# A change to a kernel

A Trainium2 kernel in raw Bass. Each change is traced through the code before it is run; then its result is given, and at the end why.

## The inputs

From the reference program:

~~~python
kernel_name = 'mk_vit_tower_cls_d1_tok_img1024_r4_9cdd1b'
~~~

The reference program's inputs, by name, type and shape:

~~~text
x: float32 [64, 3, 96, 96]
cls_tok: float32 [1, 1, 256]
L0_tok_pixel_masks: float32 [4, 1, 168, 168]
L0_tok_conv_w: float32 [256, 3, 14, 14]
L0_tok_class_emb: float32 [256]
L0_tok_la_ln_q_g: float32 [256]
L0_tok_la_ln_q_b: float32 [256]
L0_tok_la_wq: float32 [256, 256]
L0_tok_la_ln_kv_g: float32 [256]
L0_tok_la_ln_kv_b: float32 [256]
L0_tok_la_wkv: float32 [256, 512]
L0_tok_la_proj_w: float32 [256, 256]
L0_tok_la_proj_b: float32 [256]
L0_tok_ga_ln_q_g: float32 [256]
L0_tok_ga_ln_q_b: float32 [256]
L0_tok_ga_wq: float32 [256, 256]
L0_tok_ga_ln_kv_g: float32 [256]
L0_tok_ga_ln_kv_b: float32 [256]
L0_tok_ga_wkv: float32 [256, 512]
L0_tok_ga_proj_w: float32 [256, 256]
L0_tok_ga_proj_b: float32 [256]
L0_tok_mod_w: float32 [256, 256]
L0_tok_mod_b: float32 [256]
L0_attn_Wq: float32 [256, 128]
L0_attn_Wk: float32 [256, 32]
L0_attn_Wv: float32 [256, 64]
L0_attn_Wp: float32 [256, 256]
L0_attn_bp: float32 [256]
L0_ffn_gate_w: float32 [256, 8]
L0_ffn_gate_up_w: float32 [8, 256, 1024]
L0_ffn_down_w: float32 [8, 512, 256]
~~~

## The kernel

This version passes the check below. Parts that the changes do not touch are left out, as marked.

~~~python
from contextlib import ExitStack
import numpy as np
import concourse.bass as bass
import concourse.mybir as mybir
from concourse.alu_op_type import AluOpType as ALU
F32 = mybir.dt.float32
F32R = mybir.dt.float32r
ACT = mybir.ActivationFunctionType
AX = mybir.AxisListType
P = 128
B = 64
PATCH, GRID = 14, 6
KC = 3 * PATCH * PATCH
KCH = [(k * P, min(P, KC - k * P)) for k in range(-(-KC // P))]
C = 256
CC = C // P
NW = 9
TILES = 2 * NW
GT = 3
GROUPS = TILES // GT
HL, DL = 8, 32
T = 6
H, DQ, DV, KG = 16, 8, 16, 4
HS = H // 2
QW, KW, VW = H * DQ, KG * DQ, KG * DV
E, F = 8, 512
FQ = F // P
RT = 3
ROWS = RT * P
EPS = 1e-5
HI, LO = 0, 1
PRODUCTS = [(HI, HI), (HI, LO), (LO, HI)]
COL_TILES = (2, 0, 1)
FIRST = B - 2
# ... lines 35 to 40 stand in the diff
BLOCKS = [(0, 3), (3, 5), (5, 6)]
PAIR_AT = [0]
for _i0, _i1 in BLOCKS:
    PAIR_AT.append(PAIR_AT[-1] + (_i1 - _i0) * _i1)
PAIRS = PAIR_AT[-1]
ATT = 8
CTX_ORDER = (1, 2, 0, 5, 3, 4)
QKV = {"qkv_cls": (4, (0,)), "qkv0": (7, (1, 2)), "qkv1": (3, (3, 4)), "qkv_pool": (4, (5,))}
def columns(items):
    at, out = 0, {}
    for name, width in items:
        out[name] = (at, width)
        at += width
    return out, at
TOK_W, TOK_N = columns([
    ("wkv", CC * 2 * C), ("wq", CC * C), ("kv_g", CC), ("kv_b", CC), ("q_g", CC), ("q_b", CC),
    ("gq_g", CC), ("gq_b", CC), ("gkv_g", CC), ("gkv_b", CC), ("proj", CC * C), ("gwq", CC * C),
    ("gwkT", CC * C), ("gwv", CC * C), ("gproj", CC * C), ("mod", CC * C)])
ATT_W, ATT_N = columns([("qkv", CC * (QW + KW + VW)), ("wp", CC * C), ("gate", CC * E)])
CON_W, CON_N = columns([("ident", P), ("alibi", PAIRS * HS), ("headmask", CC * HL), ("expand", C),
                        ("earlier", E * E), ("later", E * E)])
BIAS_W, BIAS_N = columns([("proj_b", C), ("mod_b", C), ("bp", C)])
# ... lines 63 to 68 left out
FILLS = [
    [f"conv{i}" for i in range(0, TILES, 2)] + ["agg0", "agg1", "lo0", "lo1", "in0", "in1", "in2", "wp1"],
    [f"conv{i}" for i in range(1, TILES, 2)] + ["proj0", "proj1", "mod1", "in0", "in1", "in2"],
# ... lines 72 to 78 left out
SPLIT_N = max(2 * 2 * len(KCH) * GT * P + 2 * len(KCH) * C + 2 * 2 * CC * GT * P + 2 * CC * 2 * C,
              FQ * 2 * FFN_A + 2 * 2 * FQ * FFN_B + 2 * 2 * FQ * ROWS + 2 * CC * ROWS)
def tower_kernel(nc, xa, xb, conv_w, tok_w, att_w, consts, biases, rows, ffn_w, out):
    ctx = ExitStack()
    with ctx:
        def sb(name, shape, dt=F32):
            return ctx.enter_context(nc.sbuf_tensor(name, shape, dt))
        def sem(name):
            return ctx.enter_context(nc.semaphore(name))
# ... lines 88 to 92 left out
        bias = sb("bias", [P, BIAS_N])
        base = sb("base", [P, C])
        gpb = sb("gpb", [P, C])
        crow = sb("crow", [2, C])
# ... lines 97 to 126 left out
        gm = sb("gm", [HL, B])
        gsum = sb("gsum", [HL, B])
        grec = sb("grec", [HL, B])
# ... lines 130 to 143 left out
        def carve(space, *shapes):
            at, views = 0, []
            for shape in shapes:
# ... lines 147 to 149 left out
                views.append(v if len(shape) == 1 else v.rearrange(f"p ({' '.join(names)}) -> p {' '.join(names)}", **dict(zip(names, shape))))
# ... lines 151 to 155 left out
        x_raw, cw_raw = carve(raw[:, :], (2, len(KCH), GT * P), (len(KCH), C))
# ... lines 157 to 159 left out
        xs, cws, lns, wkvs = carve(split[:, :], (2, 2, len(KCH) * GT * P), (2, len(KCH), C),
                                   (2, 2, CC * GT * P), (2, CC * 2 * C))
        aws, bws, hids, ms = carve(split[:, :], (FQ, 2, FFN_A), (2, 2, FQ * FFN_B), (2, 2 * FQ, ROWS), (2, CC, ROWS))
        (hT,) = carve(tok[:, 0:CC * 3 * C], (CC, T, 2, B))
        (qk,) = carve(vprod[:, :, :].rearrange("p n c -> p (n c)"), (PAIRS, HS * DQ))
        pv_at = [i * (i + 1) // 2 for i in range(T + 1)]
        pv, gatt = carve(window[:, :], (pv_at[T], HS * DV), (4, B))
        inn, hb, acc, midn, ctxT, h = carve(pe_rows[:, :, :, :].rearrange("p w n c -> p (w n c)"),
                                            (RT, C), (RT, C), (RT, C), (RT, C), (2, T, B), (RT, C))
        q6, k6, v6, s6, s6b, s6c, p6, ctx5, gsub = carve(
            kv_rows[:, 1:3, :, :].rearrange("p w n c -> p (w n c)"), (T, HS * DQ), (T, 2, KW), (T, 2, VW),
            *[(PAIRS, HS)] * 4, (HS * DV,), (4, B))
        gvT, gprod, ge, gt, ge2, gt2, both, gexp = carve(keys.rearrange("p n c -> p (n c)"),
                                                   (CC, 2 * P), (CC, 2 * P), *[(RT, E, E)] * 5, (4, B))
        sg, hidf = carve(normed[:, :, :, :].rearrange("p s j c -> p (s j c)"), (2, NCOL), (2, NCOL))
        bank = [ctx.enter_context(nc.psum_tensor(f"bank{i}", [P, 512], F32)) for i in range(8)]
# ... lines 176 to 181 left out
        gproj, mod = w_tok("gproj", 1), w_tok("mod", 1)
        def w_att(name):
            a, n = ATT_W[name]
            return att[:, a:a + n].rearrange("p (c n) -> p c n", c=CC)
        wqkv, wp, gate = w_att("qkv"), w_att("wp"), w_att("gate")
        def const(name):
            a, n = CON_W[name]
            return con[:, a:a + n]
        ident = const("ident")
        def brow(name):
            a, n = BIAS_W[name]
            return bias[:, a:a + n]
        filled = [sem(f"filled{i}") for i in range(8)]
        drained = [sem(f"drained{i}") for i in range(8)]
        cw_hi, cw_split, wkv_hi, wkv_split = sem("cw_hi"), sem("cw_split"), sem("wkv_hi"), sem("wkv_split")
        x_hi, x_split = sem("x_hi"), sem("x_split")
        ln_full, ln_hi, ln_split = sem("ln_full"), sem("ln_hi"), sem("ln_split")
# ... lines 199 to 204 stand in the diff
        init_done = sem("init_done")
        stats_done, moments_done, veps_done = sem("stats_done"), sem("moments_done"), sem("veps_done")
        rstd_done, normed_done = sem("rstd_done"), sem("normed_done")
        redb_done = sem("redb_done")
        x0_hi, x0_split = sem("x0_hi"), sem("x0_split")
        x_lo_step = sem("x_lo_step")
        x_split_pool = sem("x_split_pool")
        sum_step = sem("sum_step")
        vprod_step = sem("vprod_step")
        third_done = sem("third_done")
        pool_values, dve_values = sem("pool_values"), sem("dve_values")
        soft_step = sem("soft_step")
        exp_done = sem("exp_done")
        cls_step = sem("cls_step")
        gexp_done, gstep = sem("gexp_done"), sem("gstep")
        tok_cols = sem("tok_cols")
        base_done, hb_done = sem("base_done"), sem("hb_done")
        att_step, aexp_done, ctx_done = sem("att_step"), sem("aexp_done"), sem("ctx_done")
        route_step, rexp_done = sem("route_step"), sem("rexp_done")
        gate_ready, up_ready, silu_done, hid_done = sem("gate_ready"), sem("up_ready"), sem("silu_done"), sem("hid_done")
        down_done, acc_done, out_done = sem("down_done"), sem("acc_done"), sem("out_done")
# ... lines 226 to 229 left out
        def wait_full(eng, b, name):
            eng.wait_ge(filled[b], FILLS[b].index(name) + 1)
        def wait_copied(eng, b, name):
            eng.wait_ge(drained[b], FILLS[b].index(name) + 1)
        def wait_split(eng, g):
            if g == 0:
                eng.wait_ge(x0_split, GT)
# ... lines 237 to 242 left out
        def spread(ap, axis, n):
# ... lines 244 to 246 left out
            return ap.broadcast_to(shape)
        def value_product(eng, wt, k):
            ns = slice(GT * k, GT * (k + 1))
# ... lines 250 to 254 left out
        def token_values(eng, i):
            (k, i0, i1), = [(k, *ends) for k, ends in enumerate(BLOCKS) if ends[0] <= i < ends[1]]
# ... lines 257 to 262 left out
        def _(sp):
            sp.dma_start(cw_raw[:, 0:4, :], conv_w[0:4 * P, :].rearrange("(k p) c -> p k c", p=P)).then_inc(cw_in, 16)
            sp.dma_start(cw_raw[0:KCH[4][1], 4, :], conv_w[4 * P:KC, :]).then_inc(cw_in, 16)
            for g in range(1, GROUPS):
                if g >= 2:
                    wait_split(sp, g - 2)
                sp.dma_start(x_raw[:, g % 2, 0:4, :], xa[g].rearrange("p (k n) -> p k n", k=4)).then_inc(x_in[g], 16)
                sp.dma_start(x_raw[0:KCH[4][1], g % 2, 4, :], xb[g]).then_inc(x_in[g], 16)
                if g == 1:
                    sp.dma_start(con[:, :], consts).then_inc(con_in, 16)
# ... lines 273 to 278 left out
            sp.wait_ge(cw_split, 1)
# ... lines 280 to 286 left out
            for j in range(2):
                sp.wait_ge(acc_done, RT * E + j + 1)
                for half, t in enumerate(TOKENS[j]):
                    sp.dma_start(out[:, t, :], acc[half * B:(half + 1) * B, j, :]).then_inc(out_done, 16)
            sp.wait_ge(acc_done, RT * E + RT)
            sp.dma_start(out[:, 0, :].unsqueeze(0), spread(acc[B - 1:B, 2, :], 1, B)).then_inc(out_done, 16)
            sp.dma_start(out[:, T - 1, :], acc[B:P, 2, :]).then_inc(out_done, 16)
            sp.wait_ge(out_done, 2 * RT * 16)
        @block.tensor
        def _(pe):
            def conv(i):
                b = i % 2
                g, j = divmod(i, GT)
                if g == 0:
                    pe.wait_ge(x0_split, j + 1)
                else:
                    wait_split(pe, g)
                wait_free(pe, b, f"conv{i}")
                for k, (_, n) in enumerate(KCH):
                    for m, (px, pw) in enumerate(PRODUCTS):
                        a = (k * GT + j) * P
# ... lines 308 to 313 stand in the diff
                    mm = pe.transpose(bank[b][:, n * P:(n + 1) * P], piece, ident)
                mm.then_inc(filled[b], 1)
            def turn_group(g):
                wait_normed(pe, f"conv{g}")
                for c in range(CC):
                    turn(2 + c, f"turn{g}", [normed[:, g % 2, j, c * P:(c + 1) * P] for j in range(GT)])
            def two_chunk(b, name, lhs, rhs):
                wait_free(pe, b, name)
                for c in range(CC):
                    mm = pe.matmul(bank[b][:, 0:C], lhs[:, c, :], rhs[:, c, :], start=(c == 0), stop=(c == CC - 1))
                mm.then_inc(filled[b], 1)
            def window_query_turn(wt):
                wait_normed(pe, f"red{wt}")
                turn(2, f"redT{wt}", [rednorm[:, wt, c * P:(c + 1) * P] for c in range(CC)])
            def window_query(wt):
                wait_copied(pe, 2, f"redT{wt}")
                two_chunk(3, f"q{wt}", redT, wq)
            def keys_values(i):
# ... lines 332 to 335 left out
                for c in range(CC):
                    for m, (px, pw) in enumerate(PRODUCTS):
                        a, aw = (c * GT + j) * P, 2 * c * C
                        mm = pe.matmul(bank[b][:, :], lns[:, g % 2, px, a:a + P], wkvs[:, pw, aw:aw + 2 * C],
                                       start=(c == 0 and m == 0), stop=(c == CC - 1 and m == 2))
                mm.then_inc(filled[b], 1)
            def class_column():
                wait_normed(pe, "class")
                wait_free(pe, 3, "clsT")
                for c in range(CC):
                    mm = pe.transpose(bank[3][:, 2 * c:2 * c + 2], crow[0:2, c * P:(c + 1) * P], ident[0:2, 0:2])
                mm.then_inc(filled[3], 1)
            def class_query():
                pe.wait_ge(cls_step, 1)
                wait_free(pe, 3, "gq")
                for m in range(CC):
                    for c in range(CC):
                        mm = pe.matmul(bank[3][:, m:m + 1], gwq[:, c, m * P:(m + 1) * P], clsT[:, c:c + 1],
                                       start=(c == 0), stop=(c == CC - 1))
                mm.then_inc(filled[3], 1)
            def class_keys():
                pe.wait_ge(cls_step, 2)
                wait_free(pe, 3, "u")
                for m in range(CC):
                    for c in range(CC):
                        mm = pe.matmul(bank[3][:, m * HL:(m + 1) * HL], gwkT[:, c, m * P:(m + 1) * P], gqblk[:, c, :],
                                       start=(c == 0), stop=(c == CC - 1))
                mm.then_inc(filled[3], 1)
            def tail_agg(wt, pieces):
                wait_free(pe, 0, f"agg{wt}")
                pe.wait_ge(vprod_step, VSTEPS + (VSTEPS + 2) * wt)
                for c in range(CC):
                    for n in range(pieces):
                        mm = pe.matmul(bank[0][:, c * P:(c + 1) * P], vprod[:, n, c * P:(c + 1) * P], ident,
                                       start=(n == 0), stop=(n == pieces - 1))
                mm.then_inc(filled[0], 1)
            def tail_proj(wt):
                wait_copied(pe, 0, f"agg{wt}")
                two_chunk(1, f"proj{wt}", aggT, proj)
            def tail_lo(wt):
                wait_copied(pe, 1, f"proj{wt}")
                turn(0, f"lo{wt}", [lo[:, wt, c * P:(c + 1) * P] for c in range(CC)])
            def tail_mod(wt):
                wait_copied(pe, 0, f"lo{wt}")
                two_chunk(MOD_BANK[wt], f"mod{wt}", loT, mod)
            def tail_pool(wt):
                wait_normed(pe, f"pool{wt}")
                turn(2, f"poolT{wt}", [poolnorm[:, wt, c * P:(c + 1) * P] for c in range(CC)])
            def conv_group(g):
                for i in range(GT * g, GT * (g + 1)):
                    conv(i)
# ... lines 387 to 394 stand in the diff
            conv_group(2)
            turn_group(1)
            pe.wait_ge(wkv_split, 1)
            keys_values_group(0)
            class_column()
            conv_group(3)
            turn_group(2)
            keys_values_group(1)
            pe.wait_ge(tok_in, 16)
            class_query()
            conv(GT * 4)
            conv(GT * 4 + 1)
            window_query_turn(0)
            conv(GT * 4 + 2)
            window_query(0)
            turn_group(3)
            keys_values_group(2)
            class_keys()
            conv_group(5)
# ... lines 414 to 426 left out
            def qkv(name, part=None):
# ... lines 428 to 430 left out
                for n, t in enumerate(tokens):
                    if part in (None, n):
                        for c in range(CC):
                            mm = pe.matmul(bank[b][:, n * w:(n + 1) * w], hT[:, c, t, :, :].rearrange("p s b -> p (s b)"),
                                           wqkv[:, c, :], start=(c == 0), stop=(c == CC - 1))
                if part in (None, len(tokens) - 1):
                    mm.then_inc(filled[b], 1)
            def tile_qkv(j, name, part=None):
                for c in range(CC):
                    wait_copied(pe, c, f"in{j}")
                qkv(name, part)
            def turn_context(k, b):
                i0, i1 = BLOCKS[k]
                wait_free(pe, b, f"ctx{k}")
                for n, t in enumerate([t for t in CTX_ORDER if i0 <= t < i1]):
                    for j in range(t + 1):
                        mm = pe.matmul(bank[b][:, n * P:(n + 1) * P], pv[:, pv_at[t] + j, :], ident, start=(j == 0), stop=(j == t))
                mm.then_inc(filled[b], 1)
            def out_proj(j, b, copied):
                for cb, name in copied:
                    wait_copied(pe, cb, name)
                wait_free(pe, b, f"wp{j}")
                n = CTX_ORDER.index(TOKENS[j][0])
                for half in range(2):
                    mm = pe.matmul(bank[b][:, 0:C], ctxT[:, half, n:n + 2, :].rearrange("p t b -> p (t b)"), wp[:, half, :],
                                   start=(half == 0), stop=(half == 1))
                mm.then_inc(filled[b], 1)
            def turn_mid(j, b):
                wait_normed(pe, f"mid{j}")
                turn(b, f"mid{j}", [midn[:, j, c * P:(c + 1) * P] for c in range(CC)])
            def router(j, b):
                wait_copied(pe, b, f"mid{j}")
                n = COL_TILES.index(j)
                for c in range(CC):
                    for m, (px, pw) in enumerate(PRODUCTS):
                        mm = pe.matmul(bank[4][:, j * E:(j + 1) * E], ms[:, px, c, n * P:(n + 1) * P], gsplit[:, pw, c, :],
                                       start=(c == 0 and m == 0), stop=(c == CC - 1 and m == 2))
                return mm
# ... lines 469 to 485 left out
            for c in range(CC):
                mm = pe.matmul(bank[5][0:HL, 0:2 * P], u[:, c, :], poolT[:, c, :], start=(c == 0), stop=(c == CC - 1))
            mm.then_inc(filled[5], 1)
# ... lines 489 to 491 left out
            for m in range(CC):
                for c in range(CC):
                    mm = pe.matmul(bank[4][:, m * 2 * P:(m + 1) * 2 * P], gwv[:, c, m * P:(m + 1) * P], poolT[:, c, :],
                                   start=(c == 0), stop=(c == CC - 1))
            mm.then_inc(filled[4], 1)
            pe.wait_ge(gstep, 4)
            wait_free(pe, 6, "grep")
            a, _ = CON_W["expand"]
            for m in range(CC):
                mm = pe.matmul(bank[6][:, m * 2 * P:(m + 1) * 2 * P], con[0:HL, a + m * P:a + (m + 1) * P],
                               gatt[0:HL, :, :].rearrange("h w b -> h (w b)"), start=True, stop=True)
            mm.then_inc(filled[6], 1)
            tile_qkv(1, "qkv1")
            pe.wait_ge(gstep, 5)
            two_chunk(7, "gproj", gaggT, gproj)
            turn_in(2)
            tile_qkv(2, "qkv_pool")
            pe.wait_ge(pool_values, BLOCKS[0][1])
            turn_context(0, 5)
            out_proj(0, 2, [(5, "ctx0")])
            pe.wait_ge(pool_values, BLOCKS[0][1] + 1)
            pe.wait_ge(dve_values, 1)
            turn_context(1, 6)
            out_proj(1, 0, [(6, "ctx1")])
            pe.wait_ge(ctx_done, 1)
            turn(5, "ctx2", [ctx5])
# ... lines 518 to 528 stand in the diff
                if not (isinstance(n, int) and n < 2):
                    pe.wait_ge(silu_done, n - 1)
                    pe.wait_ge(hid_done, n - 1)
                for half, b, ready in ((0, q % 2, gate_ready), (1, 5 + q % 2, up_ready)):
                    for c in range(CC):
                        for m, (pw, px) in enumerate(PRODUCTS):
                            a = (half * CC + c) * P
                            mm = pe.matmul(bank[b][:, 0:NCOL], aws[:, q, pw, a:a + P], ms[:, px, c, FIRST:ROWS],
                                           start=(c == 0 and m == 0), stop=(c == CC - 1 and m == 2))
                    mm.then_inc(ready, 1)
            def down(s, e):
                pe.wait_ge(b_split, FQ * (e + 1))
                pe.wait_ge(acc_done, RT * (e + 1))
                for j, b in ((0, 7), (1, 7), (2, 4)):
                    a = COL_TILES.index(j) * P
                    for q in range(FQ):
                        if j == 0:
                            pe.wait_ge(hid_split, FQ * e + q + 1)
                        for m, (px, pw) in enumerate(PRODUCTS):
                            mm = pe.matmul(bank[b][:, (j % 2) * C:(j % 2 + 1) * C], hids[:, px, s * FQ + q, a:a + P],
                                           bws[:, s, pw, q * C:(q + 1) * C],
                                           start=(q == 0 and m == 0), stop=(q == FQ - 1 and m == 2))
                mm.then_inc(down_done, 1)
            def expert_pair(pair, last):
                for s in range(2):
                    e = 2 * pair + s
                    for q in range(2, FQ):
                        gate_up(q, FQ * e + q)
                    if not (last and s == 1):
                        for q in range(2):
                            gate_up(q, FQ * (e + 1) + q)
                    down(s, e)
            for b in (0, 1, 5, 6):
                pe.wait_ge(drained[b], len(FILLS[b]))
            pe.wait_ge(hid_zero, 1)
            gate_up(0, 0)
            gate_up(1, 1)
            for b in (4, 7):
                pe.wait_ge(drained[b], len(FILLS[b]))
            with pe.Fori(0, E // 2 - 1) as pair:
                expert_pair(pair, False)
# ... lines 570 to 591 stand in the diff
                        act.copy(dst[0:KCH[4][1], 4, cols], x_raw[0:KCH[4][1], 0, 4, cols]).then_inc(x0_hi, 1)
                    return
                if g >= 2:
                    i = GT * (g - 1) - 1
                    wait_full(act, i % 2, f"conv{i}")
                n = 4 * GT * P
                rest = KCH[4][1]
                act.copy(xs[:, g % 2, HI, 0:n], x_raw[:, g % 2, 0:4, :].rearrange("p k n -> p (k n)"))
                act.copy(xs[0:rest, g % 2, HI, n:], x_raw[0:rest, g % 2, 4, :]).then_inc(x_hi, 1)
            def turned(g):
                if g >= 1:
                    act.wait_ge(ln_split, g)
                if g >= 2:
                    i = GT * (g - 1) - 1
                    wait_full(act, 4 + i % KV_BANKS, f"kv{i}")
                for c in range(CC):
                    wait_full(act, 2 + c, f"turn{g}")
                    affine(lnf[:, c, :], bank[2 + c][:, 0:GT * P], "kv_g", "kv_b", c).then_inc(ln_full, 1)
                    affine(lns[:, g % 2, HI, c * GT * P:(c + 1) * GT * P], bank[2 + c][:, 0:GT * P],
# ... lines 611 to 622 left out
                    wait_full(act, b, f"kv{i}")
                    if i >= NW:
                        act.wait_ge(soft_step, 2 * ((i - NW) // GT + 1))
                    act.copy(kv_rows[:, 0:wt + 2:wt + 1, n, :], bank[b][:, :].rearrange("p (k c) -> p k c", k=2)).then_inc(drained[b], 1)
            def conv_copies(g):
                for i in range(GT * g, GT * (g + 1)):
                    conv_copy(i)
            def copy_pair(name, dst):
                wait_full(act, 0, name)
                act.copy(dst[:, :, :].rearrange("p c n -> p (c n)"), bank[0][:, 0:2 * P]).then_inc(drained[0], 1)
            def window_exp(wt):
                act.wait_ge(soft_step, SOFT * wt + 8)
                act.activation(pr[:, wt, :, :], scs[:, wt, :, :], ACT.Exp, scale=C ** -0.5).then_inc(exp_done, 1)
            def weights_hi(slot, q, first):
                if first is not None:
                    act.wait_ge(ffn_in[slot], first)
                act.copy(aws[:, q, HI, :], a_raw[:, slot, q, :]).then_inc(a_hi, 1)
            def down_hi(q):
# ... lines 641 to 646 stand in the diff
            act.wait_ge(tok_in, 16)
            turned(0)
            act.copy(wkvs[:, HI, :], w_tok("wkv")).then_inc(wkv_hi, 1)
            conv_copy(GT * 2)
            conv_copy(GT * 2 + 1)
            patches_hi(3)
            conv_copy(GT * 2 + 2)
            turned(1)
            patches_hi(4)
            keys_values_copy(0)
            conv_copies(3)
            turned(2)
            patches_hi(5)
            keys_values_copy(1)
            conv_copy(GT * 4)
            conv_copy(GT * 4 + 1)
            two_pieces(2, "redT0", redT, "q_g", "q_b")
            conv_copy(GT * 4 + 2)
# ... lines 665 to 675 left out
            wait_full(act, 1, f"conv{TILES - 1}")
            weights_hi(0, 0, 16)
            keys_values_copy(5)
            def hT_copy(j):
                t0, t1 = TOKENS[j]
                for c in range(CC):
                    wait_full(act, c, f"in{j}")
                    if t0 == 0:
                        dst, src = hT[:, c, t1, :, :], spread(bank[c][:, B:P], 1, 2)
# ... lines 685 to 687 left out
            def qkv_copy(name):
                b, tokens = QKV[name]
                ts = slice(tokens[0], tokens[-1] + 1)
# ... lines 691 to 693 left out
                act.copy(q6[0:B, ts, :], got[0:B, :, 0:QW // 2])
                act.copy(q6[B:P, ts, :], got[B:P, :, QW // 2:QW])
                act.copy(k6[:, ts, :, :], spread(got[:, :, QW:QW + KW], 2, 2))
                act.copy(v6[:, ts, :, :], spread(got[:, :, QW + KW:w], 2, 2)).then_inc(drained[b], 1)
            def attention_exp(k):
                act.wait_ge(att_step, ATT * k + 5)
                pairs = slice(PAIR_AT[k], PAIR_AT[k + 1])
                act.activation(p6[:, pairs, :], s6c[:, pairs, :], ACT.Exp).then_inc(aexp_done, 1)
            def context_copy(k, b):
                i0, i1 = BLOCKS[k]
                slots = [n for n, t in enumerate(CTX_ORDER) if i0 <= t < i1]
                wait_full(act, b, f"ctx{k}")
                act.copy(ctxT[:, :, slots[0]:slots[-1] + 1, :].rearrange("p s t b -> p t s b"),
                         bank[b][:, 0:len(slots) * P].rearrange("p (t s b) -> p t s b", s=2, b=B)).then_inc(drained[b], 1)
            def experts_input_hi(j, b):
                n = COL_TILES.index(j)
                wait_full(act, b, f"mid{j}")
                act.copy(ms[:, HI, :, n * P:(n + 1) * P], bank[b][:, 0:2 * P].rearrange("p (c n) -> p c n", c=CC)).then_inc(m_hi, 1)
# ... lines 712 to 718 left out
            act.wait_ge(att_in, 16)
            act.copy(gsplit[:, HI, :, :], gate).then_inc(gate_hi, 1)
            copy_pair("agg1", aggT)
            copy_pair("lo0", loT)
            wait_full(act, MOD_BANK[0], "mod0")
            copy_pair("lo1", loT)
            two_pieces(2, "poolT0", poolT[:, :, 0:P], "gkv_g", "gkv_b")
            two_pieces(2, "poolT1", poolT[:, :, P:2 * P], "gkv_g", "gkv_b")
            hT_copy(0)
            wait_copied(act, 5, "gscore")
            act.activation(gexp[0:HL, :, :], gsub[0:HL, :, :], ACT.Exp).then_inc(gexp_done, 1)
            qkv_copy("qkv0")
            hT_copy(1)
            wait_full(act, 4, "gvT")
            act.copy(gvT[:, :, :].rearrange("p c n -> p (c n)"), bank[4][:, :]).then_inc(drained[4], 1)
            attention_exp(0)
            qkv_copy("qkv1")
# ... lines 736 to 743 stand in the diff
            experts_input_hi(1, 2)
            experts_input_hi(2, 5)
            act.wait_ge(route_step, 2)
            act.activation(rexp[:, :, :], lsub[:, :, :], ACT.Exp).then_inc(rexp_done, 1)
            def chunk(e, s, q, pair, last):
                n = FQ * e + q
                act.wait_ge(gate_ready, n + 1)
                act.activation(sg[:, q % 2, :], bank[q % 2][:, 0:NCOL], ACT.Silu).then_inc(silu_done, 1)
                if not (last and s == 1 and q + AHEAD_A >= FQ):
                    nxt = q + AHEAD_A >= FQ
                    slot = (s + nxt) % 2
                    loads = 16 * (pair + 1 + (s + nxt) // 2)
                    weights_hi(slot, (q + AHEAD_A) % FQ, loads if (q + AHEAD_A) % FQ == 0 else None)
                act.wait_ge(hid_done, n + 1)
                act.copy(hids[:, HI, s * FQ + q, FIRST:ROWS], hidf[:, q % 2, :]).then_inc(hid_hi, 1)
            with act.Fori(0, E // 2 - 1) as pair:
                for s in range(2):
# ... lines 761 to 766 left out
        def _(pool):
# ... lines 768 to 772 left out
            def window_sum(g):
                wt, first = divmod(GT * g, NW)
                for j in range(GT):
# ... lines 776 to 778 left out
                    for k in ((i - 1, i) if n == 1 else (i,)):
                        wait_copied(pool, k % 2, f"conv{k}")
# ... lines 781 to 791 left out
            def patches_lo(g):
                n = 4 * GT * P
                rest = KCH[4][1]
                pool.wait_ge(x_hi, g)
                pool.tensor_tensor(xs[:, g % 2, LO, 0:n], x_raw[:, g % 2, 0:4, :].rearrange("p k n -> p (k n)"),
                                   xs[:, g % 2, HI, 0:n].bitcast(F32), ALU.subtract).then_inc(x_lo_step, 1)
                pool.wait_ge(x_lo_step, g - POOL_FROM + 1)
                pool.tensor_tensor(xs[0:rest, g % 2, LO, n:], x_raw[0:rest, g % 2, 4, :],
                                   xs[0:rest, g % 2, HI, n:].bitcast(F32), ALU.subtract).then_inc(x_split_pool, 1)
# ... lines 801 to 826 left out
            pool.wait_ge(bias_in, 64)
            pool.wait_ge(init_done, 3)
            pool.tensor_tensor(base[:, :], base[:, :], gpb[:, :], ALU.add).then_inc(base_done, 1)
            reciprocal_root("class", 1, 2)
            patches_lo(3)
            window_sum(2)
            reciprocal_root("conv2", GT)
            patches_lo(4)
# ... lines 835 to 837 left out
            patches_lo(5)
# ... lines 839 to 845 left out
            def weights_lo(q):
                pool.wait_ge(a_hi, q + 1)
                pool.tensor_tensor(aws[:, q, LO, :], a_raw[:, 0, q, :], aws[:, q, HI, :].bitcast(F32),
                                   ALU.subtract).then_inc(a_split, 1)
# ... lines 850 to 863 left out
            pool.tensor_tensor(gsplit[:, LO, :, :], gate, gsplit[:, HI, :, :].bitcast(F32), ALU.subtract).then_inc(gate_split, 1)
# ... lines 865 to 874 left out
            def down_lo(s, q, n):
                pool.wait_ge(b_hi, n + 1)
                pool.tensor_tensor(bws[:, s, LO, q * C:(q + 1) * C], b_raw[:, s, q, :],
                                   bws[:, s, HI, q * C:(q + 1) * C].bitcast(F32), ALU.subtract).then_inc(b_split, 1)
# ... lines 879 to 883 left out
        def _(dve):
            def moments(name, rows, parts=P):
                k = LNS.index(name)
                for j, r in enumerate(rows):
# ... lines 888 to 890 left out
                for j in range(len(rows)):
# ... lines 892 to 894 left out
                dve.tensor_scalar(veps[0:parts, k, 0:len(rows)], mv[0:parts, k, 0:len(rows), 1], EPS, None,
                                  ALU.add).then_inc(veps_done, 1)
            def normalise(name, rows, outs, parts=P):
                k = LNS.index(name)
                dve.wait_ge(rstd_done, k + 1)
                for j, (r, o) in enumerate(zip(rows, outs)):
                    ins = dve.tensor_scalar(o, r, mv[0:parts, k, j, 0:1], rstd[0:parts, k, j:j + 1], ALU.subtract, ALU.mult)
# ... lines 902 to 905 left out
            def group_moments(g):
                for i in (GT * g + 1, GT * g + 2):
                    wait_copied(dve, i % 2, f"conv{i}")
                moments(f"conv{g}", group_rows(g))
            def group_normalise(g):
                if g >= 2:
                    wait_full(dve, 3, f"turn{g - 2}")
                normalise(f"conv{g}", group_rows(g), [normed[:, g % 2, j, :] for j in range(GT)])
# ... lines 914 to 917 left out
            def window_scores(wt, k):
                ns = slice(GT * k, GT * (k + 1))
# ... lines 920 to 927 left out
            def score_maximum(wt):
# ... lines 929 to 931 left out
                dve.tensor_tensor(scs[:, wt, :, :], sc[:, wt, :, :], spread(smx[:, wt, :], 1, NW), ALU.subtract).then_inc(soft_step, 1)
# ... lines 933 to 951 left out
                dve.wait_ge(redb_done, wt + 1)
                dve.tensor_tensor(lo[:, wt, :], bank[1][:, 0:C], redb[:, wt, :], ALU.add).then_inc(drained[1], 1)
                wait_copied(dve, 1, f"proj{wt}")
                moments(f"pool{wt}", [lo[:, wt, :]])
            def pool_normalise(wt):
                normalise(f"pool{wt}", [lo[:, wt, :]], [poolnorm[:, wt, :]])
            def patch_out(wt):
                b = MOD_BANK[wt]
                wait_full(dve, b, f"mod{wt}")
                dve.tensor_tensor(h[:, wt, :], bank[b][:, 0:C], brow("mod_b"), ALU.add).then_inc(drained[b], 1)
                wait_copied(dve, b, f"mod{wt}")
                moments(f"in{wt}", [h[:, wt, :]])
            def in_normalise(j):
                normalise(f"in{j}", [h[:, j, :]], [inn[:, j, :]])
            dve.memset(mhalf[:, :], -0.5).then_inc(init_done, 1)
            dve.memset(gaggT[:, :, :], 0.0).then_inc(init_done, 1)
            dve.memset(gpb[0:B, :], 0.0).then_inc(init_done, 1)
# ... lines 969 to 989 stand in the diff
                    wait_copied(dve, 2 + c, f"turn{g}")
                dve.tensor_tensor(lns[:, g % 2, LO, :], lnf[:, :, :].rearrange("p c n -> p (c n)"),
                                  lns[:, g % 2, HI, :].bitcast(F32), ALU.subtract).then_inc(ln_split, 1)
            dve.wait_ge(cw_in, 32)
# ... lines 994 to 1004 stand in the diff
            group_normalise(0)
            group_moments(1)
            group_normalise(1)
            dve.wait_ge(con_in, 32)
            moments("class", [crow[0:2, :]], 2)
            turned_lo(0)
            dve.wait_ge(wkv_hi, 1)
            dve.tensor_tensor(wkvs[:, LO, :], w_tok("wkv"), wkvs[:, HI, :].bitcast(F32), ALU.subtract).then_inc(wkv_split, 1)
            normalise("class", [crow[0:2, :]], [crow[0:2, :]], 2)
            group_moments(2)
            group_normalise(2)
            turned_lo(1)
            wait_full(dve, 3, "clsT")
            both_rows = bank[3][:, 0:2 * CC].rearrange("p (c r) -> p r c", r=2)
            dve.tensor_copy(tokT[:, :], both_rows[:, 1, :])
            dve.tensor_tensor(clsm[:, :], both_rows[:, 0, :], w_tok("gq_g"), ALU.mult).then_inc(drained[3], 1)
            wait_copied(dve, 3, "clsT")
# ... lines 1022 to 1054 left out
            def block_of(k):
                i0, i1 = BLOCKS[k]
                return i0, i1, slice(PAIR_AT[k], PAIR_AT[k + 1])
# ... lines 1058 to 1065 left out
            def att_scores(k):
# ... lines 1067 to 1078 left out
                dve.tensor_tensor(s6c[:, pairs, :].rearrange("p (i j) h -> p i j h", j=i1),
                                  s6b[:, pairs, :].rearrange("p (i j) h -> p i j h", j=i1),
                                  spread(m6[:, i0:i1, :], 2, i1), ALU.subtract).then_inc(att_step, 1)
# ... lines 1082 to 1093 left out
            def residual(j, b):
                wait_full(dve, b, f"wp{j}")
                dve.wait_ge(hb_done, j + 1)
                dve.tensor_tensor(acc[:, j, :], bank[b][:, 0:C], hb[:, j, :], ALU.add).then_inc(drained[b], 1)
                wait_copied(dve, b, f"wp{j}")
# ... lines 1099 to 1101 left out
            def experts_input_lo(j, b):
                n = COL_TILES.index(j)
                dve.wait_ge(m_hi, j + 1)
                dve.tensor_tensor(ms[:, LO, :, n * P:(n + 1) * P], bank[b][:, 0:2 * P].rearrange("p (c n) -> p c n", c=CC),
                                  ms[:, HI, :, n * P:(n + 1) * P].bitcast(F32), ALU.subtract).then_inc(drained[b], 1)
            dve.wait_ge(bias_in, 64)
# ... lines 1108 to 1126 left out
            dve.tensor_tensor(gsub[0:HL, :, :], gs.rearrange("h (w b) -> h w b", w=4), spread(gm[:, :], 1, 4),
                              ALU.subtract).then_inc(drained[5], 1)
# ... lines 1129 to 1142 left out
            dve.tensor_reduce(gaggT[:, :, B:P], gprod[:, :, :].rearrange("p c (w b) -> p c b w", w=4), AX.X,
# ... lines 1144 to 1147 left out
            dve.tensor_tensor(h[:, 2, :], bank[7][:, 0:C], base[:, :], ALU.add).then_inc(drained[7], 1)
            wait_copied(dve, 7, "gproj")
            moments("in2", [h[:, 2, :]])
            att_weights(0)
            in_normalise(2)
            att_products(1, ("qkv1",))
            att_scores(1)
            att_weights(1)
            att_wait(1, 8)
            values(4)
            att_products(2, ("qkv_pool",))
            att_scores(2)
            att_weights(2)
            att_wait(2, 8)
            values(5)
            dve.wait_ge(dve_values, 2)
            dve.tensor_reduce(ctx5[:, :], pv[:, pv_at[5]:pv_at[6], :].rearrange("p j n -> p n j"), AX.X, ALU.add).then_inc(ctx_done, 1)
            residual(0, 2)
# ... lines 1166 to 1173 stand in the diff
            def weights_lo(slot, q, n):
                dve.wait_ge(a_hi, n + 1)
                dve.tensor_tensor(aws[:, q, LO, :], a_raw[:, slot, q, :], aws[:, q, HI, :].bitcast(F32),
                                  ALU.subtract).then_inc(a_split, 1)
            def down_hi(s, q):
                dve.tensor_copy(bws[:, s, HI, q * C:(q + 1) * C], b_raw[:, s, q, :]).then_inc(b_hi, 1)
            wait_full(dve, 4, "router")
            dve.tensor_copy(lg[:, :, :].rearrange("p r e -> p (r e)"), bank[4][:, 0:RT * E]).then_inc(drained[4], 1)
            wait_copied(dve, 4, "router")
            dve.tensor_reduce(rmax[:, :], lg[:, :, :], AX.X, ALU.max).then_inc(route_step, 1)
            dve.wait_ge(route_step, 1)
            dve.tensor_tensor(lsub[:, :, :], lg[:, :, :], spread(rmax[:, :], 2, E), ALU.subtract).then_inc(route_step, 1)
            dve.tensor_tensor(ge[:, :, :, :], spread(lg[:, :, :], 2, E), spread(lg[:, :, :], 3, E), ALU.is_ge).then_inc(route_step, 1)
            dve.tensor_tensor(gt[:, :, :, :], spread(lg[:, :, :], 2, E), spread(lg[:, :, :], 3, E), ALU.is_gt).then_inc(route_step, 1)
            dve.wait_ge(route_step, 4)
            pairs = "p r e f -> p r (e f)"
            dve.tensor_tensor(ge2[:, :, :, :].rearrange(pairs), ge[:, :, :, :].rearrange(pairs),
                              spread(const("earlier"), 1, RT), ALU.mult).then_inc(route_step, 1)
# ... lines 1192 to 1215 left out
            def chunk(e, s, q, pair, last):
# ... lines 1217 to 1225 left out
                dve.tensor_tensor(hids[:, LO, s * FQ + q, FIRST:ROWS], hidf[:, q % 2, :],
                                  hids[:, HI, s * FQ + q, FIRST:ROWS].bitcast(F32), ALU.subtract).then_inc(hid_split, 1)
# ... lines 1228 to 1241 left out
def kernel(x, cls_tok, L0_tok_pixel_masks, L0_tok_conv_w, L0_tok_class_emb, L0_tok_la_ln_q_g, L0_tok_la_ln_q_b,
# ... lines 1243 to 1249 left out
    v = np.asarray(x)[:, :, :side, :side].reshape(B, 3, 2, 3, PATCH, 2, 3, PATCH)
    v = v.transpose(1, 4, 7, 2, 3, 6, 5, 0).reshape(KC, GROUPS, GT * P)
    xa = np.ascontiguousarray(v[:4 * P].reshape(4, P, GROUPS, GT * P).transpose(2, 1, 0, 3)).reshape(GROUPS, P, 4 * GT * P)
    xb = np.ascontiguousarray(v[4 * P:].transpose(1, 0, 2))
# ... lines 1254 to 1269 left out
    biases = np.concatenate([np.asarray(L0_tok_la_proj_b), np.asarray(L0_tok_mod_b), np.asarray(L0_attn_bp)])[None, :]
    rows = np.stack([np.asarray(L0_tok_ga_proj_b), np.asarray(L0_tok_class_emb), np.asarray(cls_tok).reshape(C)])
# ... lines 1272 to 1278 left out
    put("ident", np.eye(P))
    slopes = 2.0 ** (-8.0 * np.arange(1, H + 1) / H)
    for half in range(2):
# ... lines 1282 to 1284 left out
        con[half * B:(half + 1) * B, a:a + n] = np.concatenate(table)
# ... lines 1286 to 1291 left out
    arrays = {"xa": xa, "xb": xb, "conv_w": conv_w, "tok_w": tok_w, "att_w": att_w, "consts": con,
              "biases": biases, "rows": rows, "ffn_w": ffn_w}
# ... lines 1294 to 1296 left out
    out = nc.dram_tensor("out", (B, T, C), F32, kind="ExternalOutput").ap()
# ... lines 1298 to 1300 left out
~~~

## The check

Each version is built for the chip and then run in the instruction-level simulator with its race detector on. The run must end, and the outputs must be finite and agree with the reference within bounds. A version can fail by a data race, a semaphore race, a deadlock, NaN or inf, wrong values, a read of memory that it has not written, or a refusal by the build. The simulator fills memory that was never written with NaN and refuses most reads of bytes that still belong to an earlier tile.

## Change 1, to the kernel above

~~~diff
--- before.py
+++ after.py
@@ -35,6 +35,7 @@
 NCOL = 3 * P - FIRST
 SOFT = 11
 VSTEPS = 4
+FIRST_LOADS = (slice(0, P), slice(P, GT * P))
 POOL_FROM = 3
 AHEAD_A, AHEAD_B = 3, 2
 TOKENS = [(1, 2), (3, 4), (0, 5)]
@@ -199,6 +200,7 @@
         gate_hi, gate_split, m_hi = sem("gate_hi"), sem("gate_split"), sem("m_hi")
         a_hi, a_split, b_hi, b_split = sem("a_hi"), sem("a_split"), sem("b_hi"), sem("b_split")
         hid_hi, hid_split, hid_zero = sem("hid_hi"), sem("hid_split"), sem("hid_zero")
+        first_in = sem("first_in")
         x_in = [sem(f"x_in{g}") for g in range(GROUPS)]
         cw_in, tok_in, att_in, con_in = sem("cw_in"), sem("tok_in"), sem("att_in"), sem("con_in")
         bias_in, ffn_in = sem("bias_in"), [sem(f"ffn_in{i}") for i in range(2)]
@@ -308,6 +310,18 @@
                         mm = pe.matmul(bank[b][:, 0:C], xs[0:n, g % 2, px, a:a + P], cws[0:n, pw, k, :],
                                        start=(k == 0 and m == 0), stop=(k == len(KCH) - 1 and m == 2))
                 mm.then_inc(filled[b], 1)
+            def first_conv():
+                for m, (px, pw) in enumerate([(HI, HI), (LO, HI), (HI, LO)]):
+                    if m == 0:
+                        pe.wait_ge(cw_hi, 1)
+                        pe.wait_ge(x0_hi, 1)
+                    else:
+                        pe.wait_ge(*((x0_split, 1) if px == LO else (cw_split, 1)))
+                    for k, (_, n) in enumerate(KCH):
+                        a = k * GT * P
+                        mm = pe.matmul(bank[0][:, 0:C], xs[0:n, 0, px, a:a + P], cws[0:n, pw, k, :],
+                                       start=(k == 0 and m == 0), stop=(k == len(KCH) - 1 and m == 2))
+                mm.then_inc(filled[0], 1)
             def turn(b, name, pieces):
                 wait_free(pe, b, name)
                 for n, piece in enumerate(pieces):
@@ -387,8 +401,10 @@
             def keys_values_group(g):
                 for i in range(GT * g, GT * (g + 1)):
                     keys_values(i)
+            first_conv()
             pe.wait_ge(cw_split, 1)
-            conv_group(0)
+            conv(1)
+            conv(2)
             conv_group(1)
             pe.wait_ge(con_in, 32)
             turn_group(0)
@@ -518,11 +534,13 @@
             out_proj(2, 7, [(5, "ctx2")])
             turn_mid(0, 3)
             turn_mid(1, 2)
-            turn_mid(2, 5)
             pe.wait_ge(gate_split, 1)
             wait_free(pe, 4, "router")
             router(0, 3)
+            for _ in range(3):
+                pe.matmul(bank[6][:, 0:C], ident, wp[:, 0, :], start=True, stop=True)
             router(1, 2)
+            turn_mid(2, 5)
             router(2, 5).then_inc(filled[4], 1)
             def gate_up(q, n):
                 pe.wait_ge(a_split, n + 1)
@@ -570,22 +588,20 @@
             expert_pair(E // 2 - 1, True)
         @block.scalar
         def _(act):
-            act.dma_start(x_raw[:, 0, 0:4, :], xa[0].rearrange("p (k n) -> p k n", k=4)).then_inc(x_in[0], 16)
-            act.dma_start(x_raw[0:KCH[4][1], 0, 4, :], xb[0]).then_inc(x_in[0], 16)
-            act.dma_start(crow[:, :], rows[1:3, :]).then_inc(con_in, 16)
-            act.dma_start(bias[:, :], biases.broadcast_to([P, BIAS_N])).then_inc(bias_in, 16)
-            act.dma_start(base[0:B, :], rows[2:3, :].broadcast_to([B, C])).then_inc(bias_in, 16)
-            act.dma_start(base[B:P, :], rows[1:2, :].broadcast_to([B, C])).then_inc(bias_in, 16)
-            act.dma_start(gpb[B:P, :], rows[0:1, :].broadcast_to([B, C])).then_inc(bias_in, 16)
+            for cols, loaded in zip(FIRST_LOADS, (first_in, x_in[0])):
+                act.dma_start(x_raw[:, 0, 0:4, cols], xa[0].rearrange("p (k n) -> p k n", k=4)[:, :, cols]).then_inc(loaded, 16)
+                act.dma_start(x_raw[0:KCH[4][1], 0, 4, cols], xb[0][:, cols]).then_inc(loaded, 16)
             def conv_copy(i):
                 wait_full(act, i % 2, f"conv{i}")
                 act.copy(pe_rows[:, i // NW, i % NW, :], bank[i % 2][:, 0:C]).then_inc(drained[i % 2], 1)
             def affine(dst, src, gain, shift, c):
                 return act.activation(dst, src, ACT.Identity, scale=w_tok(gain)[:, c:c + 1], bias=w_tok(shift)[:, c:c + 1])
             def patches_hi(g):
-                act.wait_ge(x_in[g], 32)
-                if g == 0:
+                if g > 0:
+                    act.wait_ge(x_in[g], 32)
+                else:
                     for j in range(GT):
+                        act.wait_ge(first_in if j == 0 else x_in[0], 32)
                         cols = slice(j * P, (j + 1) * P)
                         dst = xs[:, 0, HI, :].rearrange("p (k n) -> p k n", k=len(KCH))
                         act.copy(dst[:, 0:4, cols], x_raw[:, 0, 0:4, cols])
@@ -641,6 +657,11 @@
                 act.copy(bws[:, 0, HI, q * C:(q + 1) * C], b_raw[:, 0, q, :]).then_inc(b_hi, 1)
             patches_hi(0)
             patches_hi(1)
+            act.dma_start(crow[:, :], rows[1:3, :]).then_inc(con_in, 16)
+            act.dma_start(bias[:, :], biases.broadcast_to([P, BIAS_N])).then_inc(bias_in, 16)
+            act.dma_start(base[0:B, :], rows[2:3, :].broadcast_to([B, C])).then_inc(bias_in, 16)
+            act.dma_start(base[B:P, :], rows[1:2, :].broadcast_to([B, C])).then_inc(bias_in, 16)
+            act.dma_start(gpb[B:P, :], rows[0:1, :].broadcast_to([B, C])).then_inc(bias_in, 16)
             conv_copies(0)
             patches_hi(2)
             conv_copies(1)
@@ -736,8 +757,8 @@
             hT_copy(2)
             attention_exp(1)
             qkv_copy("qkv_pool")
+            context_copy(0, 5)
             attention_exp(2)
-            context_copy(0, 5)
             context_copy(1, 6)
             context_copy(2, 5)
             experts_input_hi(0, 3)
@@ -969,21 +990,19 @@
             def patches_lo(g):
                 n = 4 * GT * P
                 rest = KCH[4][1]
-                if g == 0:
-                    part = [xs[:, 0, k, :].rearrange("p (k n) -> p k n", k=len(KCH)) for k in (HI, LO)]
-                    for j in range(GT):
-                        cols = slice(j * P, (j + 1) * P)
-                        dve.wait_ge(x0_hi, j + 1)
-                        dve.tensor_tensor(part[LO][:, 0:4, cols], x_raw[:, 0, 0:4, cols], part[HI][:, 0:4, cols].bitcast(F32),
-                                          ALU.subtract)
-                        dve.tensor_tensor(part[LO][0:rest, 4, cols], x_raw[0:rest, 0, 4, cols],
-                                          part[HI][0:rest, 4, cols].bitcast(F32), ALU.subtract).then_inc(x0_split, 1)
-                    return
                 dve.wait_ge(x_hi, g)
                 dve.tensor_tensor(xs[:, g % 2, LO, 0:n], x_raw[:, g % 2, 0:4, :].rearrange("p k n -> p (k n)"),
                                   xs[:, g % 2, HI, 0:n].bitcast(F32), ALU.subtract)
                 dve.tensor_tensor(xs[0:rest, g % 2, LO, n:], x_raw[0:rest, g % 2, 4, :],
                                   xs[0:rest, g % 2, HI, n:].bitcast(F32), ALU.subtract).then_inc(x_split, 1)
+            def first_patches_lo(j):
+                part = [xs[:, 0, k, :].rearrange("p (k n) -> p k n", k=len(KCH)) for k in (HI, LO)]
+                cols, rest = slice(j * P, (j + 1) * P), KCH[4][1]
+                dve.wait_ge(x0_hi, j + 1)
+                dve.tensor_tensor(part[LO][:, 0:4, cols], x_raw[:, 0, 0:4, cols], part[HI][:, 0:4, cols].bitcast(F32),
+                                  ALU.subtract)
+                dve.tensor_tensor(part[LO][0:rest, 4, cols], x_raw[0:rest, 0, 4, cols],
+                                  part[HI][0:rest, 4, cols].bitcast(F32), ALU.subtract).then_inc(x0_split, 1)
             def turned_lo(g):
                 dve.wait_ge(ln_full, CC * (g + 1))
                 for c in range(CC):
@@ -994,11 +1013,13 @@
             rest = KCH[4][1]
             dve.tensor_copy(cws[:, HI, 0:4, :], cw_raw[:, 0:4, :])
             dve.tensor_copy(cws[0:rest, HI, 4, :], cw_raw[0:rest, 4, :]).then_inc(cw_hi, 1)
+            first_patches_lo(0)
             dve.wait_ge(cw_hi, 1)
             dve.tensor_tensor(cws[:, LO, 0:4, :], cw_raw[:, 0:4, :], cws[:, HI, 0:4, :].bitcast(F32), ALU.subtract)
             dve.tensor_tensor(cws[0:rest, LO, 4, :], cw_raw[0:rest, 4, :], cws[0:rest, HI, 4, :].bitcast(F32),
                               ALU.subtract).then_inc(cw_split, 1)
-            patches_lo(0)
+            first_patches_lo(1)
+            first_patches_lo(2)
             patches_lo(1)
             group_moments(0)
             patches_lo(2)
@@ -1166,8 +1187,8 @@
             residual(1, 0)
             mid_normalise(0)
             mid_normalise(1)
+            experts_input_lo(0, 3)
             residual(2, 7)
-            experts_input_lo(0, 3)
             experts_input_lo(1, 2)
             mid_normalise(2)
             experts_input_lo(2, 5)
~~~

### Trace

1. The diff, in order.
 - New constant `FIRST_LOADS` = columns 0:128 and 128:384, and a new semaphore `first_in`.
 - PE: `first_conv` (bank 0, `xs` slot 0, `cws`) replaces `conv(0)`. `conv(1)` and `conv(2)` follow.
 - PE: `turn_mid(2,5)` moves behind `router(1,2)`. Three unread matmuls write bank 6 columns 0:256 from `ident` and `wp[:,0,:]`.
 - ACT: the group 0 load is split by columns. `patches_hi(0)` waits on `first_in` or `x_in[0]`. Five small DMAs move behind `patches_hi(1)`.
 - ACT: `context_copy(0,5)` moves ahead of `attention_exp(2)`.
 - DVE: `first_patches_lo(j)` replaces `patches_lo(0)`, and j=0 runs before the `cws` LO work.
 - DVE: `experts_input_lo(0,3)` moves ahead of `residual(2,7)`.

2. Loads. Each pass issues two DMAs of +16 on one semaphore: `first_in` reaches 32 and `x_in[0]` reaches 32. Shapes: `xa[0]` viewed as [128,4,384] and sliced to [128,4,128], then [128,4,256]. `xb[0][:, cols]` is [76,128], then [76,256], against `x_raw[0:76,0,4,cols]`. The slices cover 0:384 with no gap. Could ACT read bytes still in flight? j=0 waits `first_in` >= 32 and reads 0:128. j=1 and j=2 wait `x_in[0]` >= 32 and read 128:256 and 256:384. The Trainium skill says only the full count shows the data landed, and these are full counts on separate semaphores. The second load is in flight while columns 0:128 are read, but its bytes are disjoint. Closed.

3. Reload of `x_raw` slot 0. SP at g=2 calls `wait_split(sp, 0)`, which is `x0_split` >= 3. DVE raises it once per `first_patches_lo`, so 3 comes after all three LO subtractions, each behind its own `x0_hi` wait and so behind the ACT reads. The count matches the removed block.

4. `first_conv` reads. m=0 is (HI,HI): PE waits `cw_hi` >= 1 and `x0_hi` >= 1. Does `cw_hi` cover `cws[:,HI,0:4,:]`, whose copy carries no increment? The increment is on the following DVE copy. The Trainium skill describes the VectorE and ScalarE queues as strict FIFO and has the next VectorE op start only after the pipe empties, and engine-attached updates fire at completion. Thus the earlier copy is complete at the increment. The ACT pair under `x0_hi` has the same form, in its strict FIFO queue. m=1 is (LO,HI) and waits `x0_split` >= 1. m=2 is (HI,LO) and waits `cw_split` >= 1. Each operand has its writer's wait.

5. `first_conv` arithmetic. For k=0, a=0; k=2, a=768; k=4, a=1536 with n=76. `conv(0)` used (k*3+0)*128, the same. Start is true only at m=0,k=0 and stop only at m=2,k=4, giving 15 matmuls over the same three products. No other bank 0 group opens between, so bits are not cleared midway. `filled[0]` becomes 1, matching `conv0` as index 0. Bank 0 has had no earlier fill, so the missing `wait_free` guards nothing.

6. Start-up deadlock? DVE stops in `first_patches_lo(0)` for `x0_hi` 1, which needs ACT and the first load only. ACT's `patches_hi(0)` and `patches_hi(1)` need `x_in` loads; SP issues group 1 with no wait. PE then runs `conv(1)` on `x0_split` 2 and `conv(2)` on 3 plus bank 0's drain. That drain comes from `conv_copies(0)`, which ACT reaches after issuing DMAs that have no waits. No cycle.

7. Is `wait_ge(cw_hi,1)` on DVE still before the LO read of `cws`? Yes, it now follows `first_patches_lo(0)` and still precedes the subtraction. The intervening ops touch only `xs` and `x_raw`.

8. Moved DMAs. Who reads `crow`? DVE `moments("class")` after `con_in` >= 32, which is consts 16 plus crow 16. PE waits 32 too. `bias`, `base` and `gpb` total 4*16=64, and Pool and DVE wait 64 before reading. The `gpb[0:B]` memset is disjoint from `gpb[B:P]`. Those readers depend on no DMA behind an ACT wait that they satisfy: ACT reaches these issues after `x_in[1]`. Closed.

9. `context_copy(0,5)` before `attention_exp(2)`. It needs PE's `turn_context(0,5)`, which needs `pool_values` >= 3 and `qkv_pool`. ACT has already done `hT_copy(2)` and `qkv_copy("qkv_pool")`. Block 0 holds tokens 0 to 2, whose weights come from `attention_exp(0)`, not block 2. The Pool lines in between are left out, but nothing printed ties the first three values to `aexp_done` 3. `ctxT` is its own piece of `pe_rows`, separate from `p6` in `kv_rows`. `aexp_done` keeps its order 0,1,2.

10. Late DVE order. `experts_input_lo(0,3)` waits `m_hi` >= 1. ACT gives that after `context_copy(2,5)` and bank 3's `mid0`. `ctx2` needs `ctx_done`, already given by DVE; PE's `out_proj(2,7)` needs the ACT copy and bank 7's `gproj` drain, also earlier. `turn_mid(0,3)` needs `mid_normalise(0)`, earlier. So DVE is released without `residual(2,7)`. Closed.

11. PE's new order. `router(1,2)` waits `mid1` drained: DVE `residual(2,7)` then `experts_input_lo(1,2)`, the first fed by `out_proj(2,7)`, already issued. `turn_mid(2,5)` then waits for `mid_normalise(2)`, which follows and does not need a router. `router(2,5)` waits bank 5's `mid2` drain, from DVE after `m_hi` 3. The three router groups use columns 0:8, 8:16, 16:24 of bank 4, each completed before the next start, so clearing bits harms no sum.

12. The bank 6 matmuls have no wait of their own. Could ACT still be reading `ctx1`? `out_proj(1,0,[(6,"ctx1")])` made PE wait for `drained[6]` at `ctx1` earlier in program order. The later printed PE work before the dummies uses banks 5, 7, 3, 2 and 4. No reader remains. They do not touch `filled[6]`, and `gate_up` later overwrites bank 6 with start true. `ident` is [128,128] and `wp[:,0,:]` is [128,256], both in SBUF, output 1 KiB in one bank. `wp` was read by `out_proj` just before. Whether a left-out load reuses `att` is not printed; no printed carve takes it.

13. Forecast. No fault follows. The riskiest access is the unguarded bank 6 write, closed by `wait_copied` on `ctx1` in `out_proj(1, 0, ...)`. Next is PE's early read of HI parts, closed by `cw_hi` and `x0_hi`. The residual doubt lies in the omitted SP and Pool lines. The version is expected to pass.

Verdict before the run: it passes the check (chance of passing: 90 in 100).

### Result

The version passed the check.

## Why change 1 passed

A near version failed with a semaphore race:

~~~text
SemaphoreRace: Activation (I-1293) waits for semaphore $135 x_in0 >= 32, which can be met by Activation (I-1288) (incremented it to 16), Activation (I-1289) (incremented it to 32) and also by Activation (I-1290) (incremented it to 48), Activation (I-1291) (incremented it to 64): on hardware the wait may pass after either.
~~~

From that version to this one:

~~~diff
--- before.py
+++ after.py
@@ -201,4 +201,5 @@
         a_hi, a_split, b_hi, b_split = sem("a_hi"), sem("a_split"), sem("b_hi"), sem("b_split")
         hid_hi, hid_split, hid_zero = sem("hid_hi"), sem("hid_split"), sem("hid_zero")
+        first_in = sem("first_in")
         x_in = [sem(f"x_in{g}") for g in range(GROUPS)]
         cw_in, tok_in, att_in, con_in = sem("cw_in"), sem("tok_in"), sem("att_in"), sem("con_in")
@@ -588,7 +589,7 @@
         @block.scalar
         def _(act):
-            for cols in FIRST_LOADS:
-                act.dma_start(x_raw[:, 0, 0:4, cols], xa[0].rearrange("p (k n) -> p k n", k=4)[:, :, cols]).then_inc(x_in[0], 16)
-                act.dma_start(x_raw[0:KCH[4][1], 0, 4, cols], xb[0][:, cols]).then_inc(x_in[0], 16)
+            for cols, loaded in zip(FIRST_LOADS, (first_in, x_in[0])):
+                act.dma_start(x_raw[:, 0, 0:4, cols], xa[0].rearrange("p (k n) -> p k n", k=4)[:, :, cols]).then_inc(loaded, 16)
+                act.dma_start(x_raw[0:KCH[4][1], 0, 4, cols], xb[0][:, cols]).then_inc(loaded, 16)
             def conv_copy(i):
                 wait_full(act, i % 2, f"conv{i}")
@@ -601,5 +602,5 @@
                 else:
                     for j in range(GT):
-                        act.wait_ge(x_in[0], 32 if j == 0 else 64)
+                        act.wait_ge(first_in if j == 0 else x_in[0], 32)
                         cols = slice(j * P, (j + 1) * P)
                         dst = xs[:, 0, HI, :].rearrange("p (k n) -> p k n", k=len(KCH))
~~~

The easiest place to break is group 0's load, now cut at column 128 into two pairs of DMAs, with ACT reading `cols` 0:128 before it waits for the rest. All four are issued with no wait between them. What keeps it right is `for cols, loaded in zip(FIRST_LOADS, (first_in, x_in[0]))` with `act.wait_ge(first_in if j == 0 else x_in[0], 32)`. Each semaphore gets exactly two increments of 16, so 32 is its total and proves both DMAs of that pair landed.

The near version put all four on `x_in[0]` and waited for `32 if j == 0 else 64`. Its message names that wait: 32 can be met by I-1288 and I-1289, but I-1290 and I-1291 also increment the semaphore, up to 64. A value of 32 therefore does not name the first pair.

The deciding rule comes from the message and from the Trainium skill (DMA: Bandwidth & Descriptors): a DMA's increments arrive engine by engine, and DMAs in flight on one semaphore can fill each other's count. On a chip the near version could likely have read columns 0:128 before they landed; not run.

The later reload of slot 0 stays ordered by `wait_split(sp, 0)`, which is `x0_split` >= 3 after all three LO parts.

The trace in hindsight. The forecast was right. Step 2 decided it: two separate semaphores, each waited for at its full count of 32. Step 4 is false where it says the next VectorE op starts "only after the pipe empties": the Trainium skill (VectorE: DVE Perf Modes) says an op that is not held starts earlier and that DRAIN is no visibility fence. The checker accepted one increment on the second copy as covering both; this settles nothing about the chip. The other recounted numbers hold: 76 rows, 15 matmuls, `con_in` 32, `bias_in` 64. Step 9 rested partly on left-out Pool lines and step 12 on the unprinted use of `att`; the pass settles both doubts for the checker.

To carry over. When one DMA load is split so that a consumer can start on the first part, check that the early wait's semaphore receives increments only from that part, or that the later part's increments are ordered after the wait or after the increments that the wait counts.
